# A change to a kernel

A Trainium2 kernel in raw Bass. Each change is traced through the code before it is run; then its result is given, and at the end why.

## The inputs

The reference program's inputs, by name, type and shape:

~~~text
x: float32 [3125, 256]
src: int32 [100000]
dst: int32 [100000]
node_type_24: int32 [3125]
L0_gnn_emb: float32 [24, 256]
L0_gnn_le_W1: float32 [1024, 512]
L0_gnn_le_b1: float32 [1024]
L0_gnn_ln_g: float32 [1024]
L0_gnn_ln_b: float32 [1024]
L0_gnn_le_W2: float32 [256, 1024]
L0_gnn_le_b2: float32 [256]
L0_gnn_W1: float32 [256, 256]
L0_gnn_al1: float32 [4, 64]
L0_gnn_ar1: float32 [4, 64]
L0_gnn_b1: float32 [256]
L0_gnn_W2: float32 [256, 256]
L0_gnn_al2: float32 [4, 64]
L0_gnn_ar2: float32 [4, 64]
L0_gnn_b2: float32 [256]
L0_ffn_gate_w: float32 [256, 8]
L0_ffn_gate_b: float32 [8]
L0_ffn_w1: float32 [8, 256, 1024]
L0_ffn_b1: float32 [8, 1024]
L0_ffn_w2: float32 [8, 1024, 256]
L0_ffn_b2: float32 [8, 256]
L1_gnn_W_w: float32 [256, 256]
L1_gnn_W_b: float32 [256]
L1_gnn_U_w: float32 [256, 256]
L1_gnn_U_b: float32 [256]
L1_gnn_V_w: float32 [256, 256]
L1_gnn_V_b: float32 [256]
L1_gnn_attn_l: float32 [256]
L1_gnn_attn_r: float32 [256]
L1_gnn_gamma: float32 [256]
L1_gnn_beta: float32 [256]
L1_ffn_W1: float32 [256, 1024]
L1_ffn_b1: float32 [1024]
L1_ffn_Wg: float32 [1024, 8]
L1_ffn_bg: float32 [8]
L1_ffn_Wd: float32 [8, 1024, 256]
L1_ffn_bd: float32 [8, 256]
~~~

## The kernel

This version passes the check below. Parts that the changes do not touch are left out, as marked.

~~~python
from contextlib import ExitStack
import numpy as np
import concourse.bass as bass
from concourse import mybir
F32 = mybir.dt.float32
BF16 = mybir.dt.bfloat16
I32 = mybir.dt.int32
U32 = mybir.dt.uint32
ALU = mybir.AluOpType
ACT = mybir.ActivationFunctionType
AX = mybir.AxisListType
ds = bass.ds
P = 128
N = 3125
D = 256
NB = -(-N // P)
NP = NB * P
TAIL = N - (NB - 1) * P
E = 100000
EC = -(-E // P)
ET = 4
EG = ET * P
NG = (E + NB * (EG - 1)) // EG
UN = 4
NG = -(-NG // UN) * UN
GC = -(-NG // P)
H = 4
HD = D // H
HW = HD + 1
NC = 24
F = 1024
FC = F // P
KC = D // P
NE = 8
CAP = max(1, -(-5 * N // (4 * NE)))
# ... lines 36 to 66 left out
QR = 8
QM = 2
QC = QR + QM
QB = -(-N // 32)
NG4 = NB * QC
RR = 4
RING = 12
QP = 32
ST = 3 * QP
NR = -(-NB * QC * H // P)
BIG = float(2.0 ** 100)
def skewed(eng, count, unroll, front, back, peel=0):
# ... lines 79 to 109 left out
def alloc(nc, ctx, stage=""):
    def sb(name, shape, dt=F32):
        return ctx.enter_context(nc.sbuf_tensor(stage + name, shape, dt))
    def ps(name, shape, dt=F32):
        return ctx.enter_context(nc.psum_tensor(stage + name, shape, dt))
# ... lines 115 to 121 left out
    def sem(name):
        sems.append(nc.alloc_semaphore(stage + name))
        return sems[-1]
# ... lines 125 to 144 left out
        self.nc, self.C, self.A, self.p = nc, C, A, p
# ... lines 146 to 220 left out
def count_below(nc, v, dstf, junk, below, s_n, s_d):
    for b in range(NB):
        v.wait_ge(s_n, b + 1)
        to = below[:, b:b + 1] if b else below[:, NB:NB + 1]
# ... lines 225 to 230 left out
def stage_sort(nc, C, A):
    with ExitStack() as ctx:
        sb, ps, sem = alloc(nc, ctx, "sort_")
# ... lines 234 to 239 left out
        to = [sb(f"to{k}", [P, 1], I32) for k in range(2)]
# ... lines 241 to 321 left out
        for kc in range(KC):
# ... lines 323 to 326 left out
def stage_encode_count(nc, C, A):
    with ExitStack() as ctx:
        sb, ps, sem = alloc(nc, ctx, "encode_")
# ... lines 330 to 335 left out
        with ExitStack() as early:
# ... lines 337 to 361 left out
            rest = E - full * EC
# ... lines 363 to 581 left out
        sb, ps, sem = alloc(nc, ctx, "mix_")
        xn = [sb(f"xn{k}", [P, D]) for k in range(2)]
        oh = [sb(f"ohl{k}", [P, ST]) for k in range(2)]
        xT = [sb(f"xT{k}", [P, KC * P]) for k in range(2)]
        ohT = [sb(f"ohlT{k}", [ST, P], BF16) for k in range(2)]
# ... lines 587 to 596 left out
        s_oh = sem("s_oh"); s_cnt = sem("s_cnt"); s_add = sem("s_add"); s_away = sem("s_away"); s_put = sem("s_put"); s_edge = sem("s_edge"); s_L = sem("s_L"); s_back = sem("s_back"); s_iob = sem("s_iob"); s_Lp = sem("s_Lp")
# ... lines 598 to 830 left out
def stage_scores(nc, C, layer):
    with ExitStack() as ctx:
        sb, ps, sem = alloc(nc, ctx, f"scores{layer}_")
# ... lines 834 to 836 left out
        p_t = ps("p_t", [P, 512]); p_b = ps("p_b", [P, 512]); p_r = ps("p_r", [P, 512])
# ... lines 838 to 901 left out
def stage_attend_dense(nc, C, layer):
    with ExitStack() as ctx:
        sb, ps, sem = alloc(nc, ctx, f"dense{layer}_")
# ... lines 905 to 920 left out
        with nc.Block(no_gpsimd_drain=True) as block:
# ... lines 922 to 963 left out
            def _(act):
                with when_near(C, act, 1):
# ... lines 966 to 972 left out
                    def keep(c):
                        for b in range(blocks(c)):
# ... lines 975 to 977 left out
                            to = C.acc[0:rows, u * H * HW:(u + 1) * H * HW].rearrange("p (h d) -> p h d", h=H)
# ... lines 979 to 1024 left out
def stage_attend(nc, C, A, table, layer):
    with ExitStack() as ctx:
        sb, ps, sem = alloc(nc, ctx, f"attend{layer}_")
# ... lines 1028 to 1030 left out
        oh = [sb(f"oh{k}", [P, ET, P]) for k in range(2)]
        ohT = [sb(f"ohT{k}", [P, EG]) for k in range(2)]
# ... lines 1033 to 1053 left out
        with nc.Block(no_gpsimd_drain=True) as block:
# ... lines 1055 to 1170 left out
            def _(act):
                with when_near(C, act, 0):
# ... lines 1173 to 1177 left out
                    def back(g, k):
                        act.wait_ge(s_m, g * 4 + 4)
                        nc.scalar.activation(resc[k % 2][:, :], dm[:, :], ACT.Exp).then_inc(s_rc, 1)
                        act.wait_ge(s_sl, g * 2 + 2)
                        nc.scalar.activation(Gw[k % 2][:, :, :, HD], sl[:, :, :], ACT.Exp).then_inc(s_p, 1)
# ... lines 1183 to 1193 left out
            def _(pe):
                with when_near(C, pe, 0):
# ... lines 1196 to 1213 left out
                    def expand(g, k, blk):
                        pe.wait_ge(s_em, g + 1)
                        for j in range(ET):
                            t = nc.tensor.matmul(p_ex[:, j, :], ohT[k % 2][:, j * P:j * P + P], C.em[:, ds(blk * 2 * H, 2 * H)], start=True, stop=True)
                        t.then_inc(s_ex, 1)
                    def sums(g, k):
                        pe.wait_ge(s_use, g + 1)
                        for j in range(ET):
                            t = nc.tensor.matmul(p_sg[k % 2][:, :], oh[k % 2][:, j, :], Gw[k % 2][:, j, :, :].rearrange("p h d -> p (h d)"),
                                                 start=(j == 0), stop=(j == ET - 1))
                        t.then_inc(s_sg, 1)
# ... lines 1225 to 1242 left out
def stage_between(nc, C, A):
    with ExitStack() as ctx:
        sb, ps, sem = alloc(nc, ctx, "between_")
# ... lines 1246 to 1250 left out
        p_a = ps("p_a", [P, 512]); p_t = [ps(f"p_t{k}", [P, 512]) for k in range(2)]; p_f = [ps(f"p_fb{k}", [P, 512]) for k in range(2)]
# ... lines 1252 to 1321 left out
def stage_route(nc, C, A):
    with ExitStack() as ctx:
        sb, ps, sem = alloc(nc, ctx, "route_")
        bias = sb("bias2", [P, D]); den = sb("den2", [P, NB * H])
# ... lines 1326 to 1329 left out
        xT = [sb(f"xTr{k}", [P, KC * P]) for k in range(2)]
# ... lines 1331 to 1338 left out
        p_t = [ps(f"p_tr{k}", [P, 512]) for k in range(2)]; p_l = ps("p_l", [P, 512]); p_c = ps("p_c", [P, 2, 512])
# ... lines 1340 to 1576 left out
def stage_experts(nc, C, A):
    with ExitStack() as ctx:
        sb, ps, sem = alloc(nc, ctx, "experts_")
# ... lines 1580 to 1582 left out
        xT = sb("xTe", [P, KC, CAP]); hT = sb("hTe", [P, FC, CAP])
        y = sb("ye", [P, D]); safe = [sb(f"safe{k}", [P, TS, D]) for k in range(2)]
        fin = sb("fin", [P, D], U32); real = sb("real", [P, D], U32); held = sb("held", [P, D])
        p_t = ps("p_te", [P, KC, 512]); p_h = ps("p_he", [P, 2, 512]); p_y = ps("p_ye", [P, 2, 512]); p_q = ps("p_q", [P, 512])
# ... lines 1587 to 1606 left out
        with nc.Block(no_gpsimd_drain=True) as block:
# ... lines 1608 to 1670 left out
            def _(v):
# ... lines 1672 to 1763 left out
                def shared(p, bias, share, out, w):
# ... lines 1765 to 1772 left out
                    nc.vector.tensor_tensor(real[0:w, :], y[0:w, :], y[0:w, :], ALU.is_equal).then_inc(s_guard, 1)
# ... lines 1774 to 1781 left out
                for e in range(NE):
                    k = e % 2
                    if e == NE - 1:
                        v.wait_ge(s_ix, 16 * (QN // 2))
                        v.wait_ge(s_ixg, 16 * (QN - QN // 2))
                        nc.vector.tensor_tensor(C.dlq[:, :, 0:QR], C.ixq[:, :, :, 1], base[:, :].unsqueeze(2).broadcast_to([P, QN, QR]), ALU.subtract).then_inc(s_dl, 1)
                        v.wait_ge(s_mixed, 16 * (NB + 1))
                        by_block = base[:, :].rearrange("p (b j) -> p b j", j=H)
                        nc.vector.tensor_tensor(C.dlq[:, :, QR].rearrange("p (b j) -> p b j", j=H), C.mixed[:, 0:NB, 1:2].broadcast_to([P, NB, H]), by_block, ALU.subtract).then_inc(s_dl, 1)
                        nc.vector.tensor_tensor(C.dlq[:, :, QR + 1].rearrange("p (b j) -> p b j", j=H), C.mixed[:, NB:NB + 1, 1:2].broadcast_to([P, NB, H]), by_block, ALU.subtract).then_inc(s_dl, 1)
                    for t in range(TS):
                        n, w = e * TS + t, wide[t]
# ... lines 1794 to 1799 left out
            def _(act):
                for e in range(NE):
                    act.wait_ge(s_t, e + 1)
                    nc.scalar.copy(xT[:, :, :], p_t[:, :, 0:CAP]).then_inc(s_tc, 1)
                    for c in range(FC):
                        act.wait_ge(s_h, e * FC + c + 1)
                        nc.scalar.activation(hT[:, c, :], p_h[:, c % 2, 0:CAP], ACT.Relu, bias=b1[:, e, c:c + 1]).then_inc(s_hc, 1)
            @block.tensor
            def _(pe):
                def turn(e):
# ... lines 1810 to 1813 left out
                    for t in range(TS):
                        w = wide[t]
                        for c in range(KC):
                            m = nc.tensor.transpose(p_t[:, c, t * P:t * P + w], xi[k][0:w, t, c * P:c * P + P], C.ident[0:w, 0:w])
                    m.then_inc(s_t, 1)
                def hidden(e):
                    k = e % 2
                    pe.wait_ge(s_tc, e + 1)
                    if e >= 2:
                        pe.wait_ge(s_w1[k], 16 * (e // 2))
                    for c in range(FC):
# ... lines 1825 to 1827 left out
                        for kc in range(KC):
                            m = nc.tensor.matmul(p_h[:, c % 2, 0:CAP], w1[k][:, kc, c * P:c * P + P], xT[:, kc, :], start=(kc == 0), stop=(kc == KC - 1))
# ... lines 1830 to 1834 left out
                def outputs(e):
# ... lines 1836 to 1839 left out
                    for t in range(TS):
                        n, w = e * TS + t, wide[t]
# ... lines 1842 to 1852 left out
def stage_gated_in(nc, C, A):
    with ExitStack() as ctx:
        sb, ps, sem = alloc(nc, ctx, "gated_in_")
        w3 = sb("w3", [P, KC, 2 * D]); al = sb("al", [P, D]); ar = sb("ar", [P, D]); onesS = sb("onesSg", [ST, P], BF16)
# ... lines 1857 to 1871 stand in the diff
            @block.sync
            def _(sp):
                for a, at in ((0, 0), (1, 2 * D)):
                    sp.dma_start(w3[:, :, a * D:(a + 1) * D], A["w3"][:, at:at + D].rearrange("(c p) f -> p c f", p=P)).then_inc(s_w, 16)
                sp.dma_start(al[:, :], A["attn_l"].partition_broadcast(P)).then_inc(s_w, 16)
                sp.dma_start(ar[:, :], A["attn_r"].partition_broadcast(P)).then_inc(s_w, 16)
                sp.wait_ge(s_dc, 2)
                rest = NB * QC * H - (NR - 1) * P
                sp.dma_start(C.dlr_d[0:(NR - 1) * P, :].rearrange("(n p) e -> p n e", p=P), dlT[:, 0:NR - 1, :]).then_inc(s_dw, 16)
                sp.dma_start(C.dlr_d[(NR - 1) * P:NB * QC * H, :], dlT[0:rest, NR - 1, :]).then_inc(s_dw, 16)
                def back(b, k):
                    sp.wait_ge(s_row, b * 2 + 1)
                    sp.wait_ge(s_pass, b + 1)
                    sp.dma_start(C.tab3[ds(b * P, P), :], row[k][:, :]).then_inc(s_rowd[k], 16)
                def turned(b):
# ... lines 1887 to 1913 stand in the diff
                    from_step(4, gp, s_ya, b, b - 3)
# ... lines 1915 to 1925 stand in the diff
                def add_experts(b):
                    yk = yb[b % 4]
                    x = C.X[:, b * D:b * D + D]
# ... lines 1929 to 1936 left out
                def front(b, k):
                    v.wait_ge(s_std, b + 1)
                    nc.vector.reciprocal(rstd[:, b:b + 1], rstd[:, b:b + 1]).then_inc(s_rs, 1)
                    v.wait_ge(s_rs, b + 1)
                    nc.vector.scalar_tensor_tensor(out=off[:, b:b + 1], in0=mv[:, 2 * b:2 * b + 1], scalar=-1.0, in1=rstd[:, b:b + 1],
                                                   op0=ALU.mult, op1=ALU.mult).then_inc(s_off, 1)
                def residual(b, k):
                    v.wait_ge(s_xn, b + 1)
# ... lines 1945 to 1958 stand in the diff
                    if 1 <= b <= NB:
                        front(b - 1, (b - 1) % 2)
                    if b == 1:
                        v.wait_ge(s_w, 64)
# ... lines 1963 to 1969 stand in the diff
                nc.scalar.copy(dlb[:, :].rearrange("p (b i j) -> p b i j", i=QC, j=H), C.dlq[:, :, :].rearrange("p (b j) i -> p b i j", j=H)).then_inc(s_db, 1)
                act.wait_ge(s_dT, 1)
                nc.scalar.copy(dlT[:, 0:NR - 1, :], p_d[:, 0:NR - 1, :]).then_inc(s_dc, 1)
                rest = NB * QC * H - (NR - 1) * P
                nc.scalar.copy(dlT[0:rest, NR - 1, :], p_d[0:rest, NR - 1, :]).then_inc(s_dc, 1)
# ... lines 1975 to 1977 left out
                def normal(b, k):
                    act.wait_ge(s_off, b + 1)
                    if b >= 2:
                        act.wait_ge(s_t, b - 1)
                        act.wait_ge(s_x, b - 1)
                    nc.scalar.activation(xn[k][:, :], C.X[:, b * D:(b + 1) * D], ACT.Identity, bias=off[:, b:b + 1], scale=rstd[:, b:b + 1]).then_inc(s_xn, 1)
# ... lines 1984 to 2021 stand in the diff
                for n in range(NR):
                    w = min(P, NB * QC * H - n * P)
                    t = nc.tensor.transpose(p_d[0:w, n, :], dlb[:, n * P:n * P + w], C.identb[:, :])
# ... lines 2025 to 2027 left out
                def turn(b, k):
                    pe.wait_ge(s_xn, b + 1)
                    if b >= 2:
                        pe.wait_ge(s_tc, b - 1)
                    for c in range(KC):
                        t = nc.tensor.transpose(p_t[k][:, c * P:c * P + P], xn[k][:, c * P:c * P + P], C.ident[:, :])
# ... lines 2034 to 2046 stand in the diff
                        turn(b + 1, (b + 1) % 2)
                    products(b, b % 2)
def when_even(C, eng, want):
    return eng.If(eng.value_load(C.even[0:1, 0:1], min_val=0, max_val=1) == want)
def stage_strips(nc, C, A):
    with ExitStack() as ctx:
        sb, ps, sem = alloc(nc, ctx, "strips_")
        G = [C.Wd[:, k * FC * D:(k + 1) * FC * D].rearrange("p (h d) -> p h d", h=H) for k in range(NE)] + [sb(f"G{k}", [P, H, 2 * D]) for k in range(NE, RING)]
        row = [sb(f"row{k}", [ST, H, P], BF16) for k in range(RR)]; ip = sb("ip", [ST, 1]); ones = sb("ones", [ST, P], BF16)
        oh = [sb(f"oh{k}", [P, H, QP]) for k in range(4)]; nil = sb("nil", [ST, P], BF16); wu = sb("wu", [P, KC, D])
        ohT = [sb(f"ohT{k}", [ST, H * P], BF16) for k in range(2)]
# ... lines 2058 to 2061 left out
        b1 = sb("b1", [P, FC]); wgp = sb("wgp", [P, FC, QP]); sel = sb("sel", [P, NE]); LT = sb("LT", [P, P]); ipt = LT[0:ST, :]
        st = sb("st", [P, 6]); mv = sb("mv", [P, 2]); rstd = sb("rstd", [P, 1]); st2 = sb("st2", [P, 6]); mv2 = sb("mv2", [P, 2]); rstd2 = sb("rstd2", [P, 1])
        xn = sb("xn", [P, D]); xT = sb("xT", [P, KC * P]); HT = sb("HT", [P, F])
        p_b = ps("p_b", [P, H, D]); p_s = ps("p_s", [P, H, D])
        p_sg = [ps(f"p_sg{k}", [P, 2 * D]) for k in range(2)]; p_h = ps("p_h", [P, F])
        s_g = [sem(f"s_g{k}") for k in range(RING)]
        Gs = sb("Gs", [P, 1, 2 * D]); s_gs = sem("s_gs")
        s_row = [sem(f"s_row{k}") for k in range(RR)]; s_ip = sem("s_ip"); s_wr = [sem(f"s_wr{k}") for k in range(3)]; s_oT = sem("s_oT"); s_nil = sem("s_nil"); s_oh = sem("s_oh"); s_b = sem("s_b"); s_t = sem("s_t")
# ... lines 2070 to 2072 left out
        s_t2 = sem("s_t2"); s_tc = sem("s_tc"); s_h = sem("s_h"); s_he = sem("s_he"); s_l = sem("s_l"); s_lg = sem("s_lg"); s_last2 = sem("s_last2")
        BS = QR + 1
# ... lines 2075 to 2077 left out
            return G[NE + 1][:, :, :].rearrange("p h d -> p (h d)")[:, 0:F] if b == NB - 2 else C.hrow[:, :]
        def hidden(b):
            return G[NE][:, :, :].rearrange("p h d -> p (h d)") if b == NB - 1 else HT
        def strips(g):
# ... lines 2082 to 2088 stand in the diff
        def arrived(g):
            return s_g[slot(g) % RING] if g % QC <= QR else s_gs
        def last_user(n):
            b, i = divmod(n, BS)
# ... lines 2093 to 2095 left out
        def landed(g):
            return 16 * sum(strips(n) for n in range(g + 1) if arrived(n) is arrived(g)) if g % QC <= QR else 16
        def rows(g):
            return G[slot(g) % RING][:, 0:wide(g), :] if g % QC <= QR else Gs[:, :, :]
        def each_step(group, tail):
            for g in range(NG4):
                group(g)
                b, i = divmod(g, QC)
                for back in (3, 2, 1):
                    if b >= back:
                        tail(b - back, i + (back - 1) * QC)
# ... lines 2107 to 2114 left out
        with nc.Block(no_gpsimd_drain=True) as block:
            @block.sync
            def _(sp):
                with when_even(C, sp, 1):
                    def load_row(g):
                        if g >= RR:
                            sp.wait_ge(s_oT, g - RR + 1)
                        sp.dma_start(row[g % RR][:, :, :].rearrange("p j e -> p (j e)"),
                                     C.dlr_d[g * H:(g + 1) * H, :].rearrange("j e -> (j e)").partition_broadcast(ST)).then_inc(s_row[g % RR], 16)
                    def load_wr(b):
                        for s in range(3):
                            sp.dma_start(wrs[b % 3][s * QP:(s + 1) * QP, :, :],
                                         C.wr_d[s, b * P:(b + 1) * P, :].rearrange("(j p) d -> p j d", p=QP)).then_inc(s_wr[b % 3], 16)
# ... lines 2128 to 2130 left out
                    for g in range(2, RR):
# ... lines 2132 to 2143 left out
                    sp.dma_start(wu[:, :, :], A["w3"][:, D:2 * D].rearrange("(c p) f -> p c f", p=P)).then_inc(s_wu, 16)
                    load_u(0)
                    for g in range(RR, (NB + 3) * QC + 3):
                        if g < NG4:
# ... lines 2148 to 2172 left out
            def _(gp):
                with when_even(C, gp, 1):
                    for g in range(NG4):
                        b, i = divmod(g, QC)
                        n = slot(g)
                        if n >= RING and i <= QR:
                            gp.wait_ge(s_use, last_user(n - RING) + 1)
                        for j in range(strips(g)):
                            index = C.ixq[:, b * H + j, i, 0:1] if i < QR else C.mixed[:, b, 0:1]
                            gp.indirect_dma_start(out=G[n % RING][:, j, :], out_offset=None, in_=C.tab3[:, :],
                                                  in_offset=bass.IndirectOffsetOnAxis(ap=index, axis=0)).then_inc(arrived(g), 16)
                        if g == QR:
# ... lines 2185 to 2187 left out
            def _(v):
                with when_even(C, v, 1):
                    def masks(g):
                        b, i = divmod(g, QC)
# ... lines 2192 to 2202 stand in the diff
                    v.wait_ge(s_ip, 2)
                    for s in range(1, 3):
                        nc.vector.tensor_scalar(ip[s * QP:(s + 1) * QP, :], ip[s * QP:(s + 1) * QP, :], float(-s * QP), None, ALU.add).then_inc(s_ip, 1)
                    v.wait_ge(s_ip, 4)
                    def add(g):
# ... lines 2208 to 2211 left out
                        nc.vector.tensor_tensor(tv[g % 2][:, 0:wide(g), :], rows(g)[:, :, 0:D], p_b[:, 0:wide(g), :], ALU.add).then_inc(s_t, 1)
                    def group(g):
                        if g + 1 < NG4:
                            add(g + 1)
                        if g + 2 < NG4:
                            masks(g + 2)
                        v.wait_ge(s_s2, g + 1)
                        if g >= 2:
                            v.wait_ge(s_sg, g - 1)
                        nc.vector.tensor_tensor(sv[g % 2][:, 0:wide(g), 0:D], rows(g)[:, :, D:2 * D], p_s[:, 0:wide(g), :], ALU.mult).then_inc(s_use, 1)
# ... lines 2222 to 2267 left out
                    nc.vector.memset(nil[:, :], 0.0).then_inc(s_nil, 1)
# ... lines 2269 to 2272 left out
                    nc.vector.tensor_reduce(sel[:, :], C.ident[:, :].rearrange("p (s e) -> p e s", e=QP)[:, 0:NE, :], AX.X, ALU.add).then_inc(s_wg, 1)
                    add(0)
                    each_step(group, tail)
            @block.scalar
            def _(act):
                with when_even(C, act, 1):
                    def group(g):
                        act.wait_ge(s_t, g + 1)
                        if g >= 1:
                            act.wait_ge(s_use, g)
                        nc.scalar.activation(p_s[:, 0:wide(g), :], tv[g % 2][:, 0:wide(g), :], ACT.Sigmoid).then_inc(s_s2, 1)
                        if g >= 2:
                            act.wait_ge(s_sg, g - 1)
                        nc.scalar.activation(sv[g % 2][:, 0:wide(g), D:2 * D], tv[g % 2][:, 0:wide(g), :], ACT.Sigmoid).then_inc(s_s, 1)
                    def tail(b, i):
                        if i == 0:
# ... lines 2289 to 2291 left out
                            nc.scalar.copy(total[:, 0:D], p_sg[b % 2][:, 0:D]).then_inc(s_tot, 1)
                            nc.scalar.activation(total[:, D:2 * D], p_sg[b % 2][:, D:2 * D], ACT.Copy, bias=1e-6).then_inc(s_tot, 1)
# ... lines 2294 to 2299 left out
                        if i == QC + 4:
# ... lines 2301 to 2303 left out
                            nc.scalar.copy(xT[:, :], ffn(b)[:, 0:KC * P]).then_inc(s_tc, 1)
                        if i == QC + 9:
# ... lines 2306 to 2311 left out
                            for q in range(FC):
                                nc.scalar.activation(hidden(b)[:, q * P:q * P + P], ffn(b)[:, q * P:q * P + P], ACT.Gelu, bias=b1[:, q:q + 1]).then_inc(s_he, 1)
                        if i == 2 * QC + 1:
# ... lines 2315 to 2317 left out
                            nc.scalar.copy(LT[:, :], ffn(b)[:, 0:P]).then_inc(s_lt, 1)
                        if i == 2 * QC + 3:
# ... lines 2320 to 2322 left out
                            nc.scalar.copy(rowed(b)[:, 0:512], ffn(b)[:, 0:512]).then_inc(s_hr, 1)
                        if i == 2 * QC + 5:
                            act.wait_ge(s_tr, 2 * b + 2)
                            nc.scalar.copy(rowed(b)[:, 512:F], ffn(b)[:, 512:F]).then_inc(s_hr, 1)
                    each_step(group, tail)
            @block.tensor
            def _(pe):
                with when_even(C, pe, 1):
                    def expand(g):
                        b = g // QC
                        pe.wait_ge(s_oT, g + 1)
                        if g % QC == 0:
# ... lines 2335 to 2343 stand in the diff
                        pe.wait_ge(s_use, g + 1)
                        pe.wait_ge(s_s, g + 1)
# ... lines 2346 to 2376 stand in the diff
                            if b == NB - 1:
                                pe.wait_ge(s_use, NG4)
                            elif b >= 1:
                                pe.wait_ge(s_hr, 2 * b - 1)
# ... lines 2381 to 2383 left out
                        if QC + 5 <= i < QC + 8:
# ... lines 2385 to 2392 left out
                            for q in range(3 * (i - QC - 5), min(3 * (i - QC - 4), FC)):
                                for kc in range(KC):
                                    t = nc.tensor.matmul(ffn(b)[:, q * P:q * P + P], w1[:, kc, q * P:q * P + P], xT[:, kc * P:kc * P + P], start=(kc == 0), stop=(kc == KC - 1))
                                t.then_inc(s_h, 1)
                        if i == 2 * QC:
                            if b == 0:
                                pe.wait_ge(s_wg, 3)
                            pe.wait_ge(s_he, FC * b + FC)
                            for a in range(FC // H):
                                for j in range(H):
                                    q = a * H + j
# ... lines 2404 to 2411 stand in the diff
                            nc.tensor.matmul(ffn(b)[:, 512:512 + NE], LT[:, :], sel[:, :], start=True, stop=True).then_inc(s_l, 1)
                            for q in range(4):
                                t = nc.tensor.transpose(ffn(b)[:, q * P:q * P + P], hidden(b)[:, q * P:q * P + P], C.ident[:, :])
                            t.then_inc(s_tr, 1)
# ... lines 2416 to 2420 left out
                    expand(0)
                    expand(1)
                    each_step(group, tail)
def stage_gated(nc, C, A):
    with ExitStack() as ctx:
        sb, ps, sem = alloc(nc, ctx, "gated_")
        C.acc3 = C.Wd[:, 0:NB * 2 * D]; C.wr3 = sb("wr3", [P, NB * 3 * D], BF16)
        C.ix = sb("ixall", [P, NG * ET, 2], I32); C.dl = sb("dlall", [P, NG * ET])
# ... lines 2429 to 2431 left out
        oh = [sb(f"oh{k}", [P, ET, P]) for k in range(UN)]
        ohT = [sb(f"ohT{k}", [P, EG], BF16) for k in range(2)]
# ... lines 2434 to 2436 left out
        p_sg = [ps(f"p_sg{k}", [P, 2 * D]) for k in range(2)]
        s_g = [sem(f"s_g{k}") for k in range(UN)]
        s_init = sem("s_init"); s_ohb = sem("s_ohb"); s_oh = sem("s_oh"); s_T = sem("s_T"); s_cp = sem("s_cp")
        s_b = sem("s_b"); s_t = sem("s_t"); s_s = sem("s_s"); s_use = sem("s_use"); s_sg = sem("s_sg"); s_acc = sem("s_acc")
        tables = Tables(nc, C, A, sb, sem, p_sg[0], [G[k][:, :, :].rearrange("p c d -> p (c d)") for k in range(3)])
# ... lines 2442 to 2453 left out
        with nc.Block(no_gpsimd_drain=True) as block:
            @block.sync
            def _(sp):
                with when_even(C, sp, 0):
                    wr = C.wr3[:, :].rearrange("p (b s d) -> p b s d", s=3, d=D)
                    for s in range(3):
                        sp.dma_start(wr[:, :, s, :], C.wr_d[s, :, :].rearrange("(b p) d -> p b d", p=P)).then_inc(s_wr, 16)
# ... lines 2461 to 2480 left out
            def _(v):
                with when_even(C, v, 0):
# ... lines 2483 to 2491 left out
                    def one_hot(g, k):
                        from_step(2, v, s_T, g, g - 1)
                        from_step(2, v, s_oh, g, g - 1)
                        nc.vector.tensor_tensor(ohb[k % 2][:, :, :], C.iota[:, :].unsqueeze(1).broadcast_to([P, ET, P]),
# ... lines 2496 to 2535 left out
            def _(pe):
                with when_even(C, pe, 0):
# ... lines 2538 to 2543 left out
                    def expand(g, k, blk):
                        pe.wait_ge(s_cp, g + 1)
                        from_step(2, pe, s_t, g, g - 1)
                        for j in range(ET):
                            for s in range(3):
                                t = nc.tensor.matmul(p_b[k % 2][:, j, :], ohT[k % 2][:, j * P:j * P + P],
                                                     C.wr3[:, ds(blk * 3 * D + s * D, D)], start=(s == 0), stop=(s == 2))
                        t.then_inc(s_b, 1)
                    def sums(g, k):
                        pe.wait_ge(s_use, g + 1)
                        pe.wait_ge(s_oh, g + 1)
                        from_step(2, pe, s_acc, g, g - 1)
                        for j in range(ET):
                            t = nc.tensor.matmul(p_sg[k % 2][:, :], oh[k][:, j, :], sv[k % 2][:, j, :], start=(j == 0), stop=(j == ET - 1))
                        t.then_inc(s_sg, 1)
# ... lines 2559 to 2594 left out
def stage_gate(nc, C, A):
    with ExitStack() as ctx:
        sb, ps, sem = alloc(nc, ctx, "gate_")
# ... lines 2598 to 2606 left out
        xT = [sb(f"xT{k}", [P, KC * P]) for k in range(2)]
# ... lines 2608 to 2610 left out
        p_t = [ps(f"p_t{k}", [P, 512]) for k in range(2)]; p_h = [ps(f"p_h{k}", [P, 2, 512]) for k in range(2)]; p_l = ps("p_l", [P, 512]); p_r = ps("p_r", [P, 512])
# ... lines 2612 to 2615 left out
        s_wd = sem("s_wd")
        matmuls, copy_x, gelu = hidden_loops(nc, w1, b1, xT, HT, p_t, p_h, s_t, s_tc, s_h, s_hc, s_l)
        with nc.Block(no_gpsimd_drain=True) as block:
# ... lines 2619 to 2766 left out
            def _(pe):
                with when_even(C, pe, 0):
                    pe.wait_ge(s_wu, 16)
                    pe.wait_ge(s_ones, 1)
                    for b in range(NB):
# ... lines 2772 to 2774 left out
                        to = (p_l, p_r)[b % 2][:, 0:D]
# ... lines 2776 to 2798 left out
                    def back(b, k):
                        matmuls(pe, b, k)
                        if not isinstance(b, int) or b >= 1:
                            gate(b - 1, 1 - k)
# ... lines 2803 to 2808 left out
def stage_dense(nc, C, A, out):
    with ExitStack() as ctx:
        sb, ps, sem = alloc(nc, ctx, "dense_")
# ... lines 2812 to 2814 left out
        nil = sb("nil", [P, 512], BF16); s_nil = sem("s_nil"); up = sb("up", [P, P]); upb = sb("upb", [P, P], BF16); onesq = sb("onesq", [P, P], BF16); vali = sb("vali", [P, NB], I32); val = sb("val", [P, NB]); hi = sb("hi", [P, NB], BF16); lo = sb("lo", [P, 1])
# ... lines 2816 to 3050 left out
def build(nc, A, out):
    C = Consts()
    C.edge_rows = P * EC + P * QC
    def dram(name, shape, dt=F32):
        return nc.dram_tensor(name, shape, dt, kind="Internal").ap()
    C.edges = dram("edges_d", (C.edge_rows, 2), I32)
    C.gtab_d = dram("gtab_d", (2, GC * P), I32)
    C.tab1 = dram("tab1_d", (NP, TW))
    C.tab2 = dram("tab2_d", (NP, TW))
    C.tab3 = dram("tab3_d", (NP, 2 * D))
    C.rise_d = dram("rise_d", (NB * H, P))
    C.u_d = dram("u_d", (NP, D)); C.xT_d = dram("xT_d", (NP, KC * P))
    C.wr_d = dram("wr_d", (3, NP, D), BF16)
    C.hx_d = dram("hx_d", (NP, F + D))
    C.dlr_d = dram("dlr_d", (NB * QC * H, P), BF16)
    C.agg_d = dram("agg_d", (NP, 2 * D))
    C.xa_d = dram("xa_d", (NP, D))
    C.ffn_out = dram("ffn_out_d", (NE * CAP, D))
    with ExitStack() as ctx:
        sb, ps, sem = alloc(nc, ctx)
        C.X = sb("X", [P, NB * D])
        C.ident = sb("ident", [P, P]); C.bigi = sb("bigi", [P, P], BF16); C.identb = sb("identb", [P, P], BF16); C.iota = sb("iota", [P, P]); C.lab = sb("lab", [P, NB])
        C.gofs = sb("gofs", [1, GC * P], I32); C.gblk = sb("gblk_r", [1, GC * P], I32)
        C.gblkb = sb("gblkb", [P, GC * P], I32); C.gbase = sb("gbase", [P, GC * P])
        C.kept = sb("kept", [P, NB]); C.back = sb("back", [P, NB], I32)
        C.unsorted = sb("unsorted", [P, 1], I32); C.even = sb("even", [P, 1], I32)
        with ExitStack() as first:
# ... lines 3078 to 3103 left out
            C.b3S = ctx.enter_context(nc.sbuf_tensor("b3S", [ST, 3 * D], BF16, side="right"))
            ahead = ExitStack()
            def early(name, shape, dt=F32):
                return ahead.enter_context(nc.sbuf_tensor(name, shape, dt, side="right"))
# ... lines 3108 to 3111 left out
        sb, ps, sem = alloc(nc, ctx)
        C.lg = sb("lg", [P, NB, NE]); C.hrow = sb("hrow", [P, F]); C.s_rows = sem("s_rows")
# ... lines 3114 to 3160 left out
~~~

## The check

Each version is built for the chip and then run in the instruction-level simulator with its race detector on. The run must end, and the outputs must be finite and agree with the reference within bounds. A version can fail by a data race, a semaphore race, a deadlock, NaN or inf, wrong values, a read of memory that it has not written, or a refusal by the build. The simulator fills memory that was never written with NaN and refuses most reads of bytes that still belong to an earlier tile.

## Change 1, to the kernel above

~~~diff
--- before.py
+++ after.py
@@ -1857,15 +1857,16 @@
         yb = [sb(f"yb{k}", [P, D]) for k in range(4)]
         st = sb("st", [P, NB * 6]); mv = sb("mv", [P, NB * 2]); rstd = sb("rstd", [P, NB]); off = sb("off", [P, NB]); s_off = sem("s_off")
         xn = [sb(f"xng{k}", [P, D]) for k in range(2)]; xT = [sb(f"xTg{k}", [P, KC * P]) for k in range(4)]
-        row = [sb(f"rowg{k}", [P, 2 * D]) for k in range(2)]; s_xTd = [sem(f"s_xTd{k}") for k in range(4)]
-        wf = [sb(f"wf{k}", [P, D]) for k in range(3)]
-        wp = [sb(f"wp{k}", [P, 3, D], BF16) for k in range(3)]
-        s_wd = [sem(f"s_wd{k}") for k in range(3)]
-        p_t = [ps(f"p_tg{k}", [P, 512]) for k in range(2)]; p_a = [ps(f"p_ag{k}", [P, 2, 512]) for k in range(2)]
-        s_w0 = sem("s_w0"); s_w1 = sem("s_w1"); s_rs = sem("s_rs"); s_sp = sem("s_sp"); s_pass = sem("s_pass")
+        row = [sb(f"rowg{k}", [P, 2 * D]) for k in range(4)]; s_xTd = [sem(f"s_xTd{k}") for k in range(4)]
+        NW = 5
+        wf = [sb(f"wf{k}", [P, D]) for k in range(NW)]
+        wp = [sb(f"wp{k}", [P, 3, D], BF16) for k in range(NW)]
+        s_wd = [sem(f"s_wd{k}") for k in range(NW)]
+        p_t = [ps(f"p_tg{k}", [P, 512]) for k in range(2)]; p_a = [ps(f"p_ag{k}", [P, 2, D]) for k in range(4)]
+        s_w0 = sem("s_w0"); s_w1 = sem("s_w1"); s_rs = sem("s_rs"); s_sub = sem("s_sub"); s_sp = sem("s_sp"); s_pass = sem("s_pass")
         s_w = sem("s_w"); s_yb = [sem(f"s_yb{k}") for k in range(4)]; s_y = sem("s_y"); s_ya = sem("s_ya"); s_st = sem("s_st"); s_var = sem("s_var"); s_std = sem("s_std")
         s_one = sem("s_one"); s_xn = sem("s_xn"); s_t = sem("s_t"); s_tc = sem("s_tc"); s_a = sem("s_a"); s_row = sem("s_row"); s_x = sem("s_x")
-        s_rowd = [sem(f"s_rowd{k}") for k in range(2)]
+        s_rowd = [sem(f"s_rowd{k}") for k in range(4)]
         dlb = sb("dlb", [P, NB * QC * H], BF16); dlT = sb("dlT", [P, NR, P], BF16); p_d = ps("p_dg", [P, NR, P], BF16)
         s_db = sem("s_db"); s_dT = sem("s_dT"); s_dc = sem("s_dc"); s_dw = sem("s_dw")
         with nc.Block(no_gpsimd_drain=True) as block:
@@ -1887,27 +1888,30 @@
                     sp.wait_ge(s_tc, b + 1)
                     sp.dma_start(C.xT_d[ds(b * P, P), :], xT[b % 4][:, :]).then_inc(s_xTd[b % 4], 16)
                 def parts(b):
-                    sp.wait_ge(s_sp, b * 2 + 2)
-                    sp.dma_start(C.wr_d[:, b * P:(b + 1) * P, :].rearrange("s p d -> p s d"), wp[b % 3][:, :, :]).then_inc(s_wd[b % 3], 16)
-                for b in range(NB + 1):
+                    sp.wait_ge(s_sp, b + 1)
+                    sp.dma_start(C.wr_d[:, b * P:(b + 1) * P, :].rearrange("s p d -> p s d"), wp[b % NW][:, :, :]).then_inc(s_wd[b % NW], 16)
+                for b in range(NB + 4):
                     if b < NB:
                         turned(b)
-                        back(b, b % 2)
-                    if b >= 1:
-                        parts(b - 1)
-                for k in range(3):
-                    sp.wait_ge(s_wd[k], 16 * ((NB + 2 - k) // 3))
+                    if 1 <= b <= NB:
+                        back(b - 1, (b - 1) % 4)
+                    if b >= 4:
+                        parts(b - 4)
+                for k in range(NW):
+                    sp.wait_ge(s_wd[k], 16 * ((NB + NW - 1 - k) // NW))
                 for k in range(4):
                     sp.wait_ge(s_xTd[k], 16 * ((NB + 3 - k) // 4))
                 sp.wait_ge(s_dw, 32)
-                sp.wait_ge(s_rowd[0], 16 * ((NB + 1) // 2))
-                sp.wait_ge(s_rowd[1], 16 * (NB // 2))
+                for k in range(4):
+                    sp.wait_ge(s_rowd[k], 16 * ((NB + 3 - k) // 4))
             @block.gpsimd
             def _(gp):
-                def split(b):
-                    k = b % 3
+                def rest(b):
+                    k = b % NW
                     gp.wait_ge(s_w0, b + 1)
-                    nc.gpsimd.tensor_tensor(wf[k][:, :], wf[k][:, :], wp[k][:, 0, :], ALU.subtract).then_inc(s_sp, 1)
+                    nc.gpsimd.tensor_tensor(wf[k][:, :], wf[k][:, :], wp[k][:, 0, :], ALU.subtract).then_inc(s_sub, 1)
+                def third_part(b):
+                    k = b % NW
                     gp.wait_ge(s_w1, b + 1)
                     nc.gpsimd.tensor_tensor(wp[k][:, 2, :], wf[k][:, :], wp[k][:, 1, :], ALU.subtract).then_inc(s_sp, 1)
                 def gather(b):
@@ -1915,11 +1919,13 @@
                     gp.indirect_dma_start(out=yb[b % 4][:, :], out_offset=None, in_=C.ffn_out[:, :],
                                           in_offset=bass.IndirectOffsetOnAxis(ap=C.back[:, b:b + 1], axis=0)).then_inc(s_yb[b % 4], 16)
                 late = 6
-                for b in range(NB + late):
+                for b in range(NB + late + 1):
                     if b < NB:
                         gather(b)
-                    if b >= late:
-                        split(b - late)
+                    if late <= b < NB + late:
+                        rest(b - late)
+                    if b >= late + 1:
+                        third_part(b - late - 1)
             @block.vector
             def _(v):
                 nc.vector.memset(onesS[:, :], 1.0).then_inc(s_one, 1)
@@ -1945,14 +1951,14 @@
                     x = C.X[:, b * D:(b + 1) * D]
                     nc.vector.tensor_tensor(x, x, xn[k][:, :], ALU.add).then_inc(s_x, 1)
                 def back(b, k):
-                    v.wait_ge(s_a, b * 2 + 1)
-                    if b >= 2:
-                        v.wait_ge(s_rowd[k], (b - k) * 8)
-                    nc.vector.tensor_tensor(row[k][:, 0:D], p_a[k][:, 0, 0:D], al[:, :], ALU.mult).then_inc(s_row, 1)
-                    m = b % 3
-                    if b >= 3:
-                        v.wait_ge(s_sp, b * 2 - 4)
-                    nc.vector.tensor_tensor(wf[m][:, :], p_a[k][:, 0, 0:D], ar[:, :], ALU.mult).then_inc(s_row, 1)
+                    v.wait_ge(s_a, b + 1)
+                    if b >= 4:
+                        v.wait_ge(s_rowd[k], 16 * (b // 4))
+                    nc.vector.tensor_tensor(row[k][:, 0:D], p_a[k][:, 0, :], al[:, :], ALU.mult).then_inc(s_row, 1)
+                    m = b % NW
+                    if b >= NW:
+                        v.wait_ge(s_sp, b - NW + 1)
+                    nc.vector.tensor_tensor(wf[m][:, :], p_a[k][:, 0, :], ar[:, :], ALU.mult).then_inc(s_row, 1)
                 for b in range(NB + 3):
                     if b < NB:
                         add_experts(b)
@@ -1963,7 +1969,7 @@
                     if 2 <= b < NB + 2:
                         residual(b - 2, (b - 2) % 2)
                     if b >= 3:
-                        back(b - 3, (b - 3) % 2)
+                        back(b - 3, (b - 3) % 4)
                 v.wait_ge(s_x, NB)
             @block.scalar
             def _(act):
@@ -1984,38 +1990,39 @@
                 def back(b, k):
                     act.wait_ge(s_t, b + 1)
                     if b >= 4:
-                        act.wait_ge(s_a, b * 2 - 6)
+                        act.wait_ge(s_a, b - 3)
                         act.wait_ge(s_xTd[b % 4], 16 * (b // 4))
                     nc.scalar.copy(xT[b % 4][:, :], p_t[k][:, 0:KC * P]).then_inc(s_tc, 1)
                 def taken(b, k):
-                    act.wait_ge(s_a, b * 2 + 2)
-                    if b >= 2:
-                        act.wait_ge(s_rowd[k], (b - k) * 8)
-                    nc.scalar.copy(row[k][:, D:2 * D], p_a[k][:, 1, 0:D]).then_inc(s_pass, 1)
+                    act.wait_ge(s_a, b + 1)
+                    act.wait_ge(s_row, b * 2 + 2)
+                    if b >= 4:
+                        act.wait_ge(s_rowd[k], 16 * (b // 4))
+                    nc.scalar.copy(row[k][:, D:2 * D], p_a[k][:, 1, :]).then_inc(s_pass, 1)
                 def first_part(b):
                     act.wait_ge(s_row, b * 2 + 2)
-                    if b >= 3:
-                        act.wait_ge(s_wd[b % 3], 16 * (b // 3))
-                    nc.scalar.copy(wp[b % 3][:, 0, :], wf[b % 3][:, :]).then_inc(s_w0, 1)
+                    if b >= NW:
+                        act.wait_ge(s_wd[b % NW], 16 * (b // NW))
+                    nc.scalar.copy(wp[b % NW][:, 0, :], wf[b % NW][:, :]).then_inc(s_w0, 1)
                 def second_part(b):
-                    act.wait_ge(s_sp, b * 2 + 1)
-                    nc.scalar.copy(wp[b % 3][:, 1, :], wf[b % 3][:, :]).then_inc(s_w1, 1)
+                    act.wait_ge(s_sub, b + 1)
+                    nc.scalar.copy(wp[b % NW][:, 1, :], wf[b % NW][:, :]).then_inc(s_w1, 1)
                 front(0, 0)
                 front(1, 1)
                 normal(0, 0)
-                for b in range(NB + 3):
+                for b in range(NB + 4):
                     if b + 2 < NB:
                         front(b + 2, b % 2)
                     if b + 1 < NB:
                         normal(b + 1, (b + 1) % 2)
                     if b < NB:
                         back(b, b % 2)
-                    if 1 <= b <= NB:
-                        taken(b - 1, (b - 1) % 2)
+                    if 2 <= b <= NB + 1:
+                        taken(b - 2, (b - 2) % 4)
                     if 2 <= b <= NB + 1:
                         first_part(b - 2)
-                    if b >= 3:
-                        second_part(b - 3)
+                    if b >= 4:
+                        second_part(b - 4)
             @block.tensor
             def _(pe):
                 pe.wait_ge(s_db, 1)
@@ -2034,13 +2041,14 @@
                     t.then_inc(s_t, 1)
                 def products(b, k):
                     pe.wait_ge(s_tc, b + 1)
-                    if b >= 2:
-                        pe.wait_ge(s_row, (b - 1) * 2)
-                        pe.wait_ge(s_pass, b - 1)
-                    for a, bias in ((0, 0), (1, 2 * D)):
-                        for kc in range(KC):
-                            nc.tensor.matmul(p_a[k][:, a, 0:D], xT[b % 4][:, kc * P:kc * P + P], w3[:, kc, a * D:(a + 1) * D], start=(kc == 0), stop=False)
-                        nc.tensor.matmul(p_a[k][:, a, 0:D], onesS[:, :], C.b3S[:, bias:bias + D], start=False, stop=True).then_inc(s_a, 1)
+                    if b >= 4:
+                        pe.wait_ge(s_row, (b - 3) * 2)
+                        pe.wait_ge(s_pass, b - 3)
+                    to = p_a[b % 4][:, :, :].rearrange("p a d -> p (a d)")
+                    for kc in range(KC):
+                        nc.tensor.matmul(to, xT[b % 4][:, kc * P:kc * P + P], w3[:, kc, :], start=(kc == 0), stop=False)
+                    nc.tensor.matmul(p_a[b % 4][:, 0, :], onesS[:, :], C.b3S[:, 0:D], start=False, stop=False)
+                    nc.tensor.matmul(p_a[b % 4][:, 1, :], onesS[:, :], C.b3S[:, 2 * D:3 * D], start=False, stop=True).then_inc(s_a, 1)
                 turn(0, 0)
                 for b in range(NB):
                     if b + 1 < NB:
@@ -2082,7 +2090,9 @@
             b, i = divmod(g, QC)
             return min(H, QB - b * H) if i < QR else 1 if i == QR else 0
         def wide(g):
-            return H if g % QC < QR else 1
+            return strips(g) if g % QC < QR else 1
+        def shown(g):
+            return H if g % QC == 0 or g % QC >= QR else strips(g)
         def slot(g):
             b, i = divmod(g, QC)
             return b * BS + min(i, QR)
@@ -2192,11 +2202,12 @@
                         v.wait_ge(s_row[g % RR], 16 * (g // RR + 1))
                         if g >= 2:
                             v.wait_ge(s_b, g - 1)
-                        nc.vector.tensor_scalar(ohT[g % 2][:, :], row[g % RR][:, :, :].rearrange("p j e -> p (j e)"), ip[:, 0:1], None, ALU.is_equal).then_inc(s_oT, 1)
+                        n = shown(g)
+                        nc.vector.tensor_scalar(ohT[g % 2][:, 0:n * P], row[g % RR][:, 0:n, :].rearrange("p j e -> p (j e)"), ip[:, 0:1], None, ALU.is_equal).then_inc(s_oT, 1)
                         if g >= 4:
                             v.wait_ge(s_sg, g - 3)
-                        nc.vector.tensor_tensor(oh[g % 4][:, :, :], C.iota[:, 0:QP].unsqueeze(1).broadcast_to([P, H, QP]),
-                                                C.dlq[:, b * H:(b + 1) * H, i:i + 1].broadcast_to([P, H, QP]), ALU.is_equal).then_inc(s_oh, 1)
+                        nc.vector.tensor_tensor(oh[g % 4][:, 0:n, :], C.iota[:, 0:QP].unsqueeze(1).broadcast_to([P, n, QP]),
+                                                C.dlq[:, b * H:b * H + n, i:i + 1].broadcast_to([P, n, QP]), ALU.is_equal).then_inc(s_oh, 1)
                     nc.vector.tensor_tensor(ipt, C.ident[0:ST, :], C.iota[0:ST, :], ALU.mult).then_inc(s_ip, 1)
                     v.wait_ge(s_ip, 1)
                     nc.vector.tensor_reduce(ip[:, :], ipt, AX.X, ALU.add).then_inc(s_ip, 1)
@@ -2335,9 +2346,10 @@
                             pe.wait_ge(s_wr[b % 3], 48 * (b // 3 + 1))
                         if g >= 1:
                             pe.wait_ge(s_t, g)
-                        for j in range(H):
+                        regular = g % QC < QR
+                        for j in range(wide(g) if regular else H):
                             t = nc.tensor.matmul(p_b[:, j % wide(g), :], ohT[g % 2][:, j * P:j * P + P], wrs[b % 3][:, j, :],
-                                                 start=(j < wide(g)), stop=(wide(g) == H or j == H - 1))
+                                                 start=(j < wide(g)), stop=(regular or j == H - 1))
                         t.then_inc(s_b, 1)
                     def sums(g):
                         b, i = divmod(g, QC)
@@ -2346,31 +2358,35 @@
                         pe.wait_ge(s_oh, g + 1)
                         if i == 0 and b >= 2:
                             pe.wait_ge(s_tot, 2 * b - 2)
-                        for j in range(H):
+                        for j in range(shown(g)):
                             t = nc.tensor.matmul(p_sg[b % 2][j * QP:(j + 1) * QP, :], oh[g % 4][:, j, :], sv[g % 2][:, j % wide(g), :],
                                                  start=(i == 0), stop=(i == QC - 1), tile_position=(0, j * QP))
                         t.then_inc(s_sg, 1)
-                    def group(g):
-                        if g + 2 < NG4:
-                            expand(g + 2)
-                        if g == 1:
-                            pe.wait_ge(s_nil, 1)
-                        if 1 <= g % QC < 5:
-                            for n in range(4):
-                                nc.tensor.matmul(p_sg[g // QC % 2][:, :], nil[:, :], C.b3S[:, 0:2 * D], start=False, stop=False)
-                        sums(g)
                     def project(b):
                         if b == 0:
                             pe.wait_ge(s_wu, 16)
                             pe.wait_ge(s_ones, 1)
                         else:
                             pe.wait_ge(s_ur, b)
+                        if b >= 2:
+                            pe.wait_ge(s_he, FC * (b - 1))
                         pe.wait_ge(s_u, 16 * (b + 1))
                         for kc in range(KC):
                             nc.tensor.matmul(p_h[:, F - D:F], xTu[:, kc * P:kc * P + P], wu[:, kc, :], start=(kc == 0), stop=False)
                         nc.tensor.matmul(p_h[:, F - D:F], ones[:, :], C.b3S[:, D:2 * D], start=False, stop=True).then_inc(s_up, 1)
+                    def group(g):
+                        if g + 2 < NG4:
+                            expand(g + 2)
+                        if g == 1:
+                            pe.wait_ge(s_nil, 1)
+                        if g % QC == 0 and g > 0:
+                            project(g // QC - 1)
+                        if 1 <= g % QC < 5:
+                            for n in range(4):
+                                nc.tensor.matmul(p_sg[g // QC % 2][:, :], nil[:, :], C.b3S[:, 0:2 * D], start=False, stop=False)
+                        sums(g)
                     def tail(b, i):
-                        if i == 0 and b < 2:
+                        if i == 0 and b == NB - 1:
                             project(b)
                         if i == QC + 4:
                             pe.wait_ge(s_xn, b + 1)
@@ -2404,8 +2420,6 @@
                                     t = nc.tensor.matmul(ffn(b)[j * QP:(j + 1) * QP, 0:P], wgp[:, q, :], hidden(b)[:, q * P:q * P + P],
                                                          start=(a == 0), stop=(a == FC // H - 1), tile_position=(0, j * QP))
                             t.then_inc(s_l4, 1)
-                            if b + 2 < NB:
-                                project(b + 2)
                         if i == 2 * QC + 2:
                             pe.wait_ge(s_lt, b + 1)
                             pe.wait_ge(s_ur, min(b + 3, NB))
~~~

### Trace

**Step 1. Hunks in order.**
- gated_in declarations: `row` 2→4, `wf`/`wp`/`s_wd` 3→5 (`NW`), `p_a` becomes four `[P, 2, D]` tiles, new `s_sub`, `s_rowd` 2→4.
- sync: `parts` waits `s_sp` b+1, back lags by 1, parts by 4, new final counts.
- gpsimd: `split` becomes `rest` and `third_part`, one trip apart.
- vector `back`: new counts on `s_a`, `s_rowd`, `s_sp`.
- scalar: `taken` lags by 2 and waits on `s_row`; `second_part` lags by 4.
- tensor `products`: 512 columns per kc matmul, one `s_a` per block.
- strips: `wide` becomes `strips(g)`, new `shown`, narrower masks, expand and sums.
- strips: `project` moves from the tail into `group` for blocks 0 to 23.

**Step 2. Space and banks.** P·fp32 `[P, 2, 256]` is 2048 bytes, exactly one bank. `p_t` takes 2 banks, `p_a` 4, and `p_d` has NR = ceil(1000/128) = 8, so 8·128·2 = 2048 bytes, 1 bank. The sum is 7 of 8, as before. SBUF grows by 4 + 2 + 3 = 9 KiB in this stage. The full total cannot be formed, since persistent tensors are left out; the printed gated_in tensors come to about 40 KiB, while strips alone holds four 8 KiB `G` tiles plus many more. Five more semaphores are allocated; their total cannot be formed either.

**Step 3. `products` arithmetic.** `w3[:, kc, :]` holds columns 0:D from `w3` 0 and D:2D from 2D, matching the bias slices 0:D and 2D:3D. The kc=0 matmul has `start=True` over all 512 columns, clearing the bank and setting every bit. kc=1 and both bias matmuls add. Does the second half's bias disturb the first? It has `start=False`, so no. The first half never receives `stop=True`. The Trainium skill's PSUM page says the last flag behaves as 0 and has no observable effect, so values are right; a builder or simulator objection is not shown. N=512 fits one bank and the moving limit.

**Step 4. `p_a` sharing.** Vector reads half 0 and Scalar half 1 of the same bank, which would be a collision if unordered. `act.wait_ge(s_row, b * 2 + 2)` puts the Scalar read after both Vector reads of block b. Tensor's rewrite at b=4 waits `s_row` 2 and `s_pass` 1, both readers of block 0; at b=24 it waits 42 and 21, block 20. The single `s_a` sits on the last matmul, and matmuls complete in order.

**Step 5. `row` slots.** At b=4 the wait is `s_rowd[0]` 16, one store; at b=24 it is 96, and slot 0 has stores for 0,4,...,20, six. Final counts (28-k)//4 are 7,6,6,6, total 25. The store waits `s_row` 2b+1 and `s_pass` b+1, covering both halves.

**Step 6. `wf` and `wp` slots.** Chain for block b: Vector `wf` → `s_row` → `first_part` → `s_w0` → `rest` → `s_sub` → `second_part` → `s_w1` → `third_part` → `s_sp`. The in-place `wf` write by GpSimd and its later read on GpSimd are separated by the trip through Scalar's wait on `s_sub`, so completion is enforced. Vector's reuse at b=5 waits `s_sp` 1, after every reader of block 0. `first_part` at b=5 waits `s_wd[0]` 16, and parts 1 and 2 inherit it. Final (29-k)//5 is 5 for all k, total 25. `xT` at b=4 waits `s_a` 1, products(0), matching the one increment per block.

**Step 7. Can gated_in hang?** Scalar trip b needs Vector back(b-2), in Vector trip b+1. That trip needs `s_std` b+1 (Scalar trip b-2), `s_xn` b (trip b-2), and `s_a` b-1 (Scalar back(b-2)). All are older. `first_part(b-2)` already required the same Vector trip. `second_part(b-4)` needs rest(b-4), GpSimd trip b+2, whose gather needs `s_ya` b-1 and whose predecessor third_part(b-6) needs Scalar trip b-2. Vector back(b) at trip b+3 needs third_part(b-5), GpSimd trip b+2, needing Scalar trip b-1, whose `taken(b-3)` needs Vector trip b. Every edge points backwards.
Sync trip b ends on parts(b-4), needing Scalar trip b, which needs only `turned(b-4)`. Tail: `taken` and `first_part` end at NB+1, `second_part(24)` at NB+3, rest(24) at GpSimd NB+5, third_part(24) at NB+6, inside `NB + late + 1`. No cycle appears.

**Step 8. Narrow last block.** QB = 98, so strips is 4 for b<24 and 2 for b=24, i<8. At g=240 `shown` is 4, `wide` 2: masks fill four strips, sums reads `sv[:, j % 2]`, written this step. At g=241..247 both are 2. At i=8,9 `shown` is 4 and `wide` 1. Are quadrants 2 and 3 of `p_sg` opened? Yes: i=0 starts all four, and i=9 ends all four. Do the different `sv` values for strips 2 and 3 matter? They target rows 64 to 127 of block 24, while only 3125-3072 = 53 rows are real. The values are finite.

**Step 9. Expand.** For wide 2, j=0,1 write `p_b` strips 0,1 with `start=True`; clearing bits leaves data, and each is complete in one matmul. For i≥8, four matmuls accumulate into strip 0 using four mask strips, all written because `shown` is 4. `tv`, `p_s`, `sv` and `rows` all use the same `wide`, so no unwritten strip is read; `arrived` still counts the two gathers.

**Step 10. `project` moved.** Old project(b) ran at step (b+1)·QC, and the new one does too, but before `sums`. It writes `p_h` columns 768:1024. For b≥2 the lost protection was `s_he` FC·(b-2)+FC; the new `pe.wait_ge(s_he, FC * (b - 1))` is equal. The old consumer wait `s_ur` b remains. Later transposes still wait `s_ur` min(b+3, NB). Blocks 0..23 come from g=10..240, and 24 from the tail: once each.

**Step 11. Does the earlier wait hang?** Scalar's Gelu for block b-2 stands at step b·QC+9, one before. Its group needs `s_t` and `s_use` from Vector and `s_sg` from sums(g'-2); the Tensor work behind them is already issued. The Gelu's matmuls stand at i up to QC+7, also earlier. The load of `xTu` and the read behind `s_ur` are in lines left out; no printed line makes them depend on sums of that step.

**Step 12. Weighing.** No fault follows from printed lines. The riskiest access is the Scalar read of half 1 in a bank shared with Vector, closed by `act.wait_ge(s_row, b * 2 + 2)`; the moved `project` is closed by the `s_he` wait. Residual risk lies in unseen space and the unstopped half bank. The forecast is a pass.

Verdict before the run: it passes the check (chance of passing: 82 in 100).

### Result

The version passed the check. It also gave the right result on a Trainium2 chip.

## Why change 1 passed

A near version failed with a data race:

~~~text
PsumBankConflict: PSUM bank conflict (core 0): Activation READ(gated_in_p_ag0) and the earlier DVE READ(gated_in_p_ag0) both use PSUM bank 2, partitions 0-31, and nothing orders them: the earlier instruction is DVE instruction #3527 and engine Activation is only synchronized with DVE instructions through #3524.
Prior Instruction I-28834 : DVE TensorTensor out=[dt.float32@gated_in_wf0_set:[[256, 128], [1, 256]]] in=[dt.float32@gated_in_p_ag0_set:[[512, 128], [1, 256]], dt.float32@gated_in_ar_set:[[256, 128], [1, 256]]] op=AluOpType.mult  update:S[gated_in_s_row]++1
[cut]
~~~

From that version to this one (the hunks that bear on the fault; 5 others are left out):

~~~diff
--- before.py
+++ after.py
@@ -1953,11 +1953,11 @@
                 def back(b, k):
                     v.wait_ge(s_a, b + 1)
-                    if b >= 2:
-                        v.wait_ge(s_rowd[k], (b - k) * 8)
-                    nc.vector.tensor_tensor(row[k][:, 0:D], p_a[b % 4][:, 0, :], al[:, :], ALU.mult).then_inc(s_row, 1)
+                    if b >= 4:
+                        v.wait_ge(s_rowd[k], 16 * (b // 4))
+                    nc.vector.tensor_tensor(row[k][:, 0:D], p_a[k][:, 0, :], al[:, :], ALU.mult).then_inc(s_row, 1)
                     m = b % NW
                     if b >= NW:
                         v.wait_ge(s_sp, b - NW + 1)
-                    nc.vector.tensor_tensor(wf[m][:, :], p_a[b % 4][:, 0, :], ar[:, :], ALU.mult).then_inc(s_row, 1)
+                    nc.vector.tensor_tensor(wf[m][:, :], p_a[k][:, 0, :], ar[:, :], ALU.mult).then_inc(s_row, 1)
                 for b in range(NB + 3):
                     if b < NB:
@@ -1996,7 +1996,8 @@
                 def taken(b, k):
                     act.wait_ge(s_a, b + 1)
-                    if b >= 2:
-                        act.wait_ge(s_rowd[k], (b - k) * 8)
-                    nc.scalar.copy(row[k][:, D:2 * D], p_a[b % 4][:, 1, :]).then_inc(s_pass, 1)
+                    act.wait_ge(s_row, b * 2 + 2)
+                    if b >= 4:
+                        act.wait_ge(s_rowd[k], 16 * (b // 4))
+                    nc.scalar.copy(row[k][:, D:2 * D], p_a[k][:, 1, :]).then_inc(s_pass, 1)
                 def first_part(b):
                     act.wait_ge(s_row, b * 2 + 2)
@@ -2017,6 +2018,6 @@
                     if b < NB:
                         back(b, b % 2)
-                    if 1 <= b <= NB:
-                        taken(b - 1, (b - 1) % 2)
+                    if 2 <= b <= NB + 1:
+                        taken(b - 2, (b - 2) % 4)
                     if 2 <= b <= NB + 1:
                         first_part(b - 2)
~~~

The easiest place to break was the new layout of `p_a`. Each tile went from `[P, 2, 512]`, with its halves in separate banks, to `[P, 2, D]`, which is 2048 bytes and one bank. Vector multiplies half 0 twice (into `row` and `wf`), while Scalar copies half 1. Disjoint columns do not help: the Trainium skill's PSUM page says two engines on one bank and quadrant collide, reads against reads included.

In `taken`, the wait `act.wait_ge(s_row, b * 2 + 2)` keeps it right. Both multiplies of block b must complete before the copy starts. Tensor's rewrite four blocks later waits for `(b - 3) * 2` on `s_row` and `b - 3` on `s_pass`, so all readers are finished.

The near version's `taken` waited for `s_a`, and from b=2 for `s_rowd`, but not for block b's `s_row`. Its message names a Scalar read of `gated_in_p_ag0` against DVE #3527, the multiply into `gated_in_wf0`, with Scalar synchronized only through #3524. Its `first_part` did wait on `s_row`, but for an older block. The kernel before the change also lacked that wait; its separate banks protected it.

The later `taken(b - 2, (b - 2) % 4)` stands beside `first_part(b - 2)`, which needs the same count. The four `row` slots are not what orders the two reads.

The trace in hindsight. The forecast was right. Step 4 decided it: it named the Vector and Scalar reads in one bank and the `s_row` wait, which the near run confirms.

Step 7 has one false phrase: Scalar trip b "needs only `turned(b-4)`" from sync. It also needs the row store of block b-6, through `s_rowd`, and `parts(b-7)`, through `s_wd`. Those stand in sync trips b-5 and b-3, so there is still no cycle.

The pass settles for the checker the doubts about space, semaphore count and the first half bank that never gets `stop=True`; the separate chip run gave the right result too. Step 2's totals and step 11's `xTu` load rested on left-out lines.

To carry over. When two PSUM halves read by different engines are packed from two banks into one, check that a wait orders those engines' accesses, even if both only read and their columns are disjoint.
